# A change to a kernel

A Trainium2 kernel in raw Bass. Each change is traced through the code before it is run; then its result is given, and at the end why.

## The inputs

The reference program's inputs, by name, type and shape:

~~~text
x: float32 [2, 512, 128]
ctx_1024: float32 [2, 32, 128]
mask_BxSxS2_bf0: bool [2, 512, 32]
mask_BxS2_bf0: bool [2, 32]
mask_Bx1xSxS2_if1: int32 [2, 1, 512, 32]
L0_attn_qkv_w: float32 [384, 128]
L0_attn_qkv_b: float32 [384]
L0_attn_proj_w: float32 [128, 128]
L0_attn_proj_b: float32 [128]
L0_xattn_Wq: float32 [128, 128]
L0_xattn_bq: float32 [128]
L0_xattn_Wk: float32 [128, 128]
L0_xattn_bk: float32 [128]
L0_xattn_Wv: float32 [128, 128]
L0_xattn_bv: float32 [128]
L0_xattn_Wo: float32 [128, 128]
L0_xattn_bo: float32 [128]
L0_ffn_w1: float32 [512, 128]
L0_ffn_b1: float32 [512]
L0_ffn_w2: float32 [128, 512]
L0_ffn_b2: float32 [128]
L1_attn_Wq: float32 [128, 128]
L1_attn_Wk: float32 [128, 128]
L1_attn_Wv: float32 [128, 128]
L1_attn_Wo: float32 [128, 128]
L1_attn_bo: float32 [128]
L1_xattn_Wv: float32 [128, 128]
L1_xattn_Wk: float32 [128, 128]
L1_xattn_Wq: float32 [128, 128]
L1_xattn_Wo: float32 [128, 128]
L1_xattn_bo: float32 [128]
L1_ffn_W1: float32 [512, 128]
L1_ffn_b1: float32 [512]
L1_ffn_W2: float32 [128, 512]
L1_ffn_b2: float32 [128]
~~~

## The kernel

This version passes the check below. Parts that the changes do not touch are left out, as marked.

~~~python
from contextlib import ExitStack
import numpy as np
import concourse.bass as bass
from concourse import mybir
from concourse.alu_op_type import AluOpType as ALU
F32 = mybir.dt.float32
BF16 = mybir.dt.bfloat16
U8 = mybir.dt.uint8
I32 = mybir.dt.int32
ACT = mybir.ActivationFunctionType
AX = mybir.AxisListType
RMAX = bass.bass_isa.ReduceOp.max
RADD = bass.bass_isa.ReduceOp.add
B, S, D, H, S2, F = 2, 512, 128, 16, 32, 512
HD = D // H
P = 128
NT = B * S // P
TB = S // P
T = B * S
FC = F // P
# ... lines 21 to 25 left out
ROUND = 1.5 * 2.0 ** 23
# ... lines 27 to 29 left out
for _n, _w in (("qkv", 384), ("proj", D), ("xq0", D), ("xk0", D), ("xv0", D), ("xo0", D), ("aq", D), ("ak", D),
# ... lines 31 to 33 left out
W_COLS = _c
C_AT = {"bq": 0, "bk": 1, "xbq": 2, "xbk": 3, "b1": 4}
C_COLS = 4 + FC
R_AT = {}
_c = 0
for _n, _w in (("qkv_b", 384), ("xbv", D), ("res0", D), ("res1", D), ("res2", D), ("res3", D), ("res4", D), ("res5", D), ("g_b1", F)):
    R_AT[_n] = (_c, _c + _w)
    _c += _w
R_COLS = _c
K_AT = {}
_c = 0
for _n, _w in (("ident", P), ("headblk", P), ("head16", H), ("pairmask", 2), ("causal", P), ("causalT", P),
               ("blkK", H * S2), ("blkV", 4 * (D + H)), ("rep", H * S2)):
# ... lines 47 to 52 stand in the diff
    def put(name, a):
        k[:, K_AT[name][0]:K_AT[name][1]] = a.reshape(P, -1)
    put("ident", np.eye(P))
    put("headblk", (p[:, None] // HD == p[None, :] // HD))
# ... lines 57 to 59 left out
    put("causal", np.where(p[None, :] > p[:, None], NEG, 0.0))
    put("causalT", np.where(p[:, None] > p[None, :], NEG, 0.0))
    hk = np.arange(H * S2)
    put("blkK", (p[:, None] // HD == hk[None, :] // S2))
    v = np.zeros((P, 4, D + H))
    for j in range(4):
        v[:, j, :D] = (p[None, :] // HD == 4 * j + p[:, None] // S2)
        v[:, j, D:] = (np.arange(H)[None, :] == 4 * j + p[:, None] // S2)
    put("blkV", v)
    put("rep", np.where(p[:, None] < S2, p[:, None] == hk[None, :] % S2, 0.0))
# ... lines 70 to 81 left out
LEAD = 6
def build(nc, x, xT, wT, cols, rows, consts, ctxT, w1, w2, g1, g2, m0, m1, out):
    ctx = ExitStack()
    with ctx:
        def sb(name, shape, dt=F32):
            return ctx.enter_context(nc.sbuf_tensor(name, shape, dt))
        names = {}
        def sem(name):
            if name not in names:
                names[name] = ctx.enter_context(nc.semaphore(name))
            return names[name]
        ps = ctx.enter_context(nc.psum_tensor("ps", [P, 8, 512], F32))
        bounce = nc.dram_tensor("bounce", (2, B, P, 3, S), BF16, kind="Internal").ap()
        def bank(n):
            return ps[:, n, :]
        W = sb("W", [P, W_COLS])
        C = sb("C", [P, C_COLS])
        R = sb("R", [P, R_COLS])
        K = sb("K", [P, K_COLS])
        XTQ = sb("XTQ", [P, 3 * T])
        XT = [XTQ[:, i * T:(i + 1) * T] for i in range(2)]
        QT = XTQ[:, 2 * T:3 * T]
        PE_ = XTQ[:, 0:2 * HEADW].rearrange("p (a n) -> p a n", a=2)
        X = [sb(f"X{i}", [P, NT, D]) for i in range(2)]
# ... lines 106 to 117 left out
        identB = sb("identB", [P, P], BF16)
        causalB = sb("causalB", [P, P], BF16)
        causalTB = sb("causalTB", [P, P], BF16)
        repB = sb("repB", [S2, H * S2], BF16)
        eps1 = sb("eps1", [P, 1])
        HH = sb("HH", [P, FC * T])
# ... lines 124 to 126 left out
        KT, QE, KE = (scratch[:, i * T:(i + 1) * T] for i in range(3))
# ... lines 128 to 134 left out
        HQ = KUall[0][:, 0:FC * T]
# ... lines 136 to 138 left out
        WNAMES = ("w1n", "w2n", "g1n", "g2n")
        WN = {n: KUall[1][:, 2 * F * i:2 * F * (i + 1)].bitcast(F32) for i, n in enumerate(WNAMES)}
        WQ = {n: KUall[1][:, F * (8 + i):F * (9 + i)] for i, n in enumerate(WNAMES)}
        wtmp = KUall[1][:, 12 * F:14 * F].bitcast(F32)
        qsum = sb("qsum", [P, B])
        ksum = sb("ksum", [P, B])
        wden = sb("wden", [P, B, 2, H])
# ... lines 146 to 153 left out
        kvm = sb("kvm", [P, B, D])
        ones = sb("ones", [P, P])
        CT = sb("CT", [P, B * S2])
        CR = sb("CR", [P, B, 4, S2])
# ... lines 158 to 164 stand in the diff
        padf = sb("padf", [S2, B])
        mraw1 = sb("mraw1", [S2, T], I32)
        mf = sb("mf", [S2, T])
        MB = sb("MB", [S2, 2, T], BF16)
# ... lines 169 to 176 left out
        OT = sb("OT", [P, S])
        rz = sb("rz", [P, 2, TB, QUAD])
        WQT = {n: sb(n + "t", [P, F], BF16) for n in WN}
        wam = sb("wam", [P, 8])
        ws = sb("ws", [P, 8])
        winv = sb("winv", [P, 8])
        gsum = sb("gsum", [P, 2])
        gall = sb("gall", [P, 2])
        fs = sb("fs", [P, 16])
        fall = sb("fall", [P, 2])
        HQT = sb("HQT", [P, 2, F], BF16)
        hmax = sb("hmax", [P, 8])
        bq1 = sb("bq1", [P, FC])
        sc1 = sb("sc1", [P, FC])
        isc1 = sb("isc1", [P, FC])
# ... lines 192 to 195 left out
        def w(name):
            return W[:, W_AT[name][0]:W_AT[name][1]]
        def row(name):
            return R[:, R_AT[name][0]:R_AT[name][1]]
        def k(name):
            return K[:, K_AT[name][0]:K_AT[name][1]]
        def tile(t, n=P):
            return slice(t * n, (t + 1) * n)
        def batch(b):
            return slice(b * TB, (b + 1) * TB)
        def heads(a):
            return a.unsqueeze(2).to_broadcast([P, a.shape[1], HD])
        def split(a, n):
            return a.rearrange("p (a b) -> p a b", b=n)
        block = ctx.enter_context(nc.Block())
# ... lines 211 to 223 stand in the diff
                src = a.rearrange("(j p) d -> p j d", p=P) if a.shape[0] == F else a
                dst = split(WN[n][:, :], D) if a.shape[0] == F else WN[n][:, :]
                sp.dma_start(dst, src).then_inc(sem(n + "_loaded"), 16)
            sp.wait_ge(sem("ks_ones"), 1)
            for b in range(B):
                sl = slice(b * S, (b + 1) * S)
                for n, (name, src, dst) in enumerate((("q", QC, QS), ("k", KC, KS))):
                    sp.wait_ge(sem(f"{name}_split"), b + 1)
                    sp.dma_start(bounce[n, b, :, :, :], src[:, :, sl]).then_inc(sem(f"{name}_out{b}"), 16)
                for n, (name, src, dst) in enumerate((("q", QC, QS), ("k", KC, KS))):
                    sp.wait_ge(sem(f"{name}_out{b}"), 16)
                    stored = bounce[n, b, :, :, :].rearrange("(h r) c n -> c r h n", r=16)
                    for at, count, part_q, part_k in STACKS:
                        for i in range(count):
                            part = part_q + i if n == 0 else part_k
                            sp.dma_start(dst[16 * (at + i):16 * (at + i) + 16, :, sl], stored[part, :, :, :]
                                         ).then_inc(sem(f"{name}_stacked{b}"), 16)
            for b in range(B):
                sp.wait_ge(sem(f"ln_applied{b}"), 6)
                sp.dma_start(out[b].rearrange("(t p) d -> p t d", p=P), X[0][:, b * TB:(b + 1) * TB, :]
                             ).then_inc(sem("stored"), 16)
            sp.wait_ge(sem("stored"), 16 * B)
        @block.gpsimd
        def _(pool):
            chain = [0]
            def step(ins):
                chain[0] += 1
                ins.then_inc(sem("pool_step"), 1)
                pool.wait_ge(sem("pool_step"), chain[0])
            nc.gpsimd.memset(half[:, :], -0.5).then_inc(sem("half_set"), 1)
            nc.gpsimd.memset(ones[:, :], 1.0).then_inc(sem("ones_set"), 1)
            nc.gpsimd.memset(NS[:, :, :, :], 0.0).then_inc(sem("ns_cleared"), 1)
# ... lines 256 to 263 stand in the diff
            pool.wait_ge(sem("rows_loaded"), 16)
# ... lines 265 to 274 stand in the diff
            for b in range(B):
                sl = slice(b * S, (b + 1) * S)
                step(nc.gpsimd.tensor_scalar(mf[:, sl], mraw0[:, sl], padf[:, b:b + 1], NEG, ALU.add, ALU.mult))
            step(nc.gpsimd.tensor_copy(MB[:, 0, :], mf[:, :]))
            step(nc.gpsimd.tensor_scalar(mf[:, :], mraw1[:, :], 0.0, -1e20, ALU.is_equal, ALU.mult))
            nc.gpsimd.tensor_copy(MB[:, 1, :], mf[:, :]).then_inc(sem("masks_ready"), 1)
            def ln_pool(l):
                for b in range(B):
                    pool.wait_ge(sem("ln_var"), B * l + b + 1)
                    sl = batch(b)
                    power = nc.gpsimd.tensor_tensor(rstd[:, sl], varp[:, sl], half[:, sl], ALU.pow)
                    if b == 0:
                        step(power)
                        power = nc.gpsimd.tensor_tensor(nbias[:, sl], nmean[:, sl], rstd[:, sl], ALU.mult)
                    power.then_inc(sem("ln_rstd"), 1)
                if l in (0, 2, 3, 4):
                    for b in range(B):
                        pool.wait_ge(sem(f"ln_applied{b}"), l + 1)
# ... lines 293 to 304 stand in the diff
            nc.gpsimd.partition_all_reduce(fall[:, 1:2], fs[:, 1:2], P, RMAX).then_inc(sem("hall_ready"), 1)
            pool.wait_ge(sem("hq_ready"), FC)
            nc.gpsimd.memset(KS[ROWS1:P, :, :], 1.0).then_inc(sem("ks_ones"), 1)
            pool.wait_ge(sem("ks_ones"), 1)
            for l in range(2, 6):
                ln_pool(l)
        @block.scalar
        def _(act):
            def ln_apply(l):
                act.wait_ge(sem("ln_rstd"), B * l + 1)
                for t in range(TB):
# ... lines 316 to 321 stand in the diff
            def att_copy(l, b):
                act.wait_ge(sem("attT_psum"), B * ATTN[l] + b + 1)
                nc.scalar.copy(ATTT[:, b * S:(b + 1) * S], bank(4 + b)).then_inc(sem("attT_ready"), 1)
            def cross(l, n):
                for b in range(B):
                    xt_copy(l, b)
                    act.wait_ge(sem("xq_psum"), B * n + b + 1)
                    nc.scalar.activation(QT[:, b * S:(b + 1) * S], bank(4 + b), ACT.Identity,
                                         bias=C[:, 2:3] if n == 0 else 0.0).then_inc(sem("xq_ready"), 1)
                for t in range(NT):
# ... lines 332 to 336 left out
                    if t == NT - 1:
                        att_copy(l, 0)
                    act.wait_ge(sem("xp_transposed"), NT * n + t + 1)
                    if t >= 2:
# ... lines 341 to 352 stand in the diff
                                     accum_out=qsum[:, b:b + 1])
                nc.scalar.activation(KT[:, b * S:(b + 1) * S], bank(2 * b + 1), ACT.Sigmoid, bias=C[:, 1:2],
                                     accum_out=ksum[:, b:b + 1]).then_inc(sem("fqk_ready"), 1)
            for b in range(B):
# ... lines 357 to 362 stand in the diff
                nc.scalar.activation(fa[:, b, :], ps[:, b, 0:TB * H], ACT.Sigmoid,
                                     bias=eps1[:, 0:1]).then_inc(sem("alloc_ready"), 1)
                act.wait_ge(sem("con_clipped"), b + 1)
                nc.scalar.activation(comp[:, b, :], alloc_in[:, b, :], ACT.Exp).then_inc(sem("comp_ready"), 1)
            att_copy(0, 0)
            att_copy(0, 1)
            ln_apply(0)
# ... lines 370 to 375 stand in the diff
                act.wait_ge(sem("fh_psum"), n + 1)
                nc.scalar.activation(HH[:, j * T + b * S:j * T + (b + 1) * S], bank(n % 4), ACT.Relu,
                                     bias=bq1[:, j:j + 1], scale=sc1[:, j:j + 1]).then_inc(sem("fh_ready"), 1)
            ln_apply(2)
            for b in range(B):
                sl = slice(b * S, (b + 1) * S)
                xt_copy(3, b)
                for n, (name, C3) in enumerate((("q", QC), ("k", KC))):
                    act.wait_ge(sem(f"a{name}_psum"), b + 1)
                    nc.scalar.copy(C3[:, 0, sl], bank(2 * n + b)).then_inc(sem(f"{name}_high"), 1)
                for n, (name, C3) in enumerate((("q", QC), ("k", KC))):
                    act.wait_ge(sem(f"{name}_rest"), b + 1)
                    nc.scalar.copy(C3[:, 1, sl], rest[:, n, :]).then_inc(sem(f"{name}_middle"), 1)
            for n in range(LEAD - 1, NH + LEAD + 1):
                c = n - LEAD
                g = (c + 1) // QUAD
                if (c + 1) % QUAD == 0 and g < NH // QUAD:
# ... lines 393 to 395 left out
                    nc.scalar.copy(QS[ROWS1:ROWS2, r:r + QUAD // 2, b * S:(b + 1) * S],
                                   split(bank(6 + g % 2).bitcast(BF16), S)[ROWS1:ROWS2, :, :]
                                   ).then_inc(sem("negmT_ready"), 1)
                if 0 <= c < NH:
# ... lines 400 to 402 left out
                    nc.scalar.activation(PE_[:, c % 2, :], ps[:, 3:6, :].rearrange("p a b -> p (a b)")[:, 0:HEADW],
                                         ACT.Exp, scale=SCALE).then_inc(sem("aexp_ready"), 1)
                if c >= QUAD and c % QUAD == 0:
# ... lines 406 to 409 left out
                    nc.scalar.copy(OT[:, :], bank(6 + g % 2)).then_inc(sem("o_ready"), 1)
# ... lines 411 to 415 left out
            nc.scalar.copy(XQT[:, :], bank(4).bitcast(BF16)).then_inc(sem("gxT_ready"), 1)
            for t in range(NT + LAG):
                if t < NT:
                    act.wait_ge(sem("gh_biased"), t + 1)
                    sl = HH[:, t * F:(t + 1) * F]
                    nc.scalar.activation(sl, sl, ACT.Gelu).then_inc(sem("gh_ready"), 1)
                if t >= LAG:
# ... lines 423 to 426 left out
                    nc.scalar.copy(HQT[:, u % 2, :], bank(4 + u % 2).bitcast(BF16)[:, 0:F]).then_inc(sem("ghT_ready"), 1)
            ln_apply(5)
        @block.vector
        def _(dve):
            chain = [0]
            def step(ins):
                chain[0] += 1
                ins.then_inc(sem("dve_step"), 1)
                dve.wait_ge(sem("dve_step"), chain[0])
            def layer_norm(l, residual):
                for b in range(B):
# ... lines 438 to 444 left out
                    sl = batch(b)
                    if b == 0:
                        nc.vector.tensor_scalar(nmean[:, sl], mv[:, sl, 0], -1.0, None, ALU.mult)
                    nc.vector.tensor_scalar(varp[:, sl], mv[:, sl, 1], 1e-5, None, ALU.add).then_inc(sem("ln_var"), 1)
                dve.wait_ge(sem("ln_rstd"), B * l + 2)
                for t in range(TB, NT):
                    last = nc.vector.tensor_scalar(X[(l + 1) % 2][:, t, :], RES[:, t, :], mv[:, t, 0:1], rstd[:, t:t + 1],
                                                   ALU.subtract, ALU.mult)
                last.then_inc(sem("ln_applied1"), 1)
            def attn_residual(l, order):
                def residual(b):
                    dve.wait_ge(sem("y_psum"), B * l + b + 1)
                    dve.wait_ge(sem("xb_ready"), B * order + b + 1)
                    step(nc.vector.tensor_tensor(RES[:, batch(b), :], split(bank(4 + b), D), XB[:, batch(b), :], ALU.add))
                return residual
            def cross(l, n):
                for t in range(NT + 3):
                    if t < NT:
                        dve.wait_ge(sem("xs_psum"), NT * n + t + 1)
                        s3 = split(bank(t % 2), S2)
                        step(nc.vector.tensor_reduce(xmax[:, t, :], s3, AX.X, ALU.max))
                        if t >= 2:
                            dve.wait_ge(sem("xp_ready"), NT * n + t - 1)
                        nc.vector.tensor_tensor(SS[:, t % 2, :, :], s3, xmax[:, t, :].unsqueeze(2).to_broadcast([P, H, S2]),
                                                ALU.subtract).then_inc(sem("xs_shifted"), 1)
                    if t >= 3:
# ... lines 471 to 473 left out
                        step(nc.vector.reciprocal(xz[:, u % 2, :], o[:, D:D + H]))
                        if n == 0:
                            step(nc.vector.tensor_scalar(xv[:, u % 2, :], xmax[:, u, :], NEG / 2, None, ALU.is_gt))
# ... lines 477 to 520 stand in the diff
                nc.vector.tensor_scalar(QE[:, sl], QT[:, sl], 1e-6, None, ALU.add)
                nc.vector.tensor_scalar(KE[:, sl], KT[:, sl], 1e-6, None, ALU.add)
                nc.vector.tensor_scalar(wden[:, b, 0, :], k("head16"), ksum[:, b:b + 1], None, ALU.mult)
                step(nc.vector.tensor_scalar(wden[:, b, 1, :], k("head16"), qsum[:, b:b + 1], None, ALU.mult))
                nc.vector.scalar_tensor_tensor(wden[:, b, :, :], k("head16").unsqueeze(1).to_broadcast([P, 2, H]), 1e-6,
                                               wden[:, b, :, :], ALU.mult, ALU.add).then_inc(sem("wden_ready"), 1)
            for b in range(B):
# ... lines 528 to 533 stand in the diff
                    step(nc.vector.tensor_tensor(wcon[:, b, a, :], ps[:, 2 + b, tile(a, H)], k("head16"), ALU.mult))
                    step(nc.vector.tensor_reduce(sums[:, b, a:a + 1], wcon[:, b, a, :], AX.X, ALU.add))
                    step(nc.vector.tensor_scalar(sums[:, b, a:a + 1], sums[:, b, a:a + 1], 1e-6, None, ALU.add))
                    last = nc.vector.tensor_scalar(wcon[:, b, a, :], k("head16"), sums[:, b, a:a + 1], None, ALU.mult)
# ... lines 538 to 543 stand in the diff
                nc.vector.tensor_scalar(alloc_in[:, b, :], alloc_in[:, b, :], -1.0, None, ALU.max).then_inc(sem("con_clipped"), 1)
            for b in range(B):
                dve.wait_ge(sem("comp_ready"), b + 1)
                v = QKV[:, b * TB:(b + 1) * TB, 2 * D:3 * D]
# ... lines 548 to 553 stand in the diff
                step(nc.vector.reciprocal(zr[:, b, :], ps[:, 4 + b, D:D + H]))
                dve.wait_ge(sem("alloc_ready"), b + 1)
# ... lines 556 to 585 stand in the diff
            nc.vector.tensor_copy(fs[:, 2:3], fs[:, 0:1]).then_inc(sem("xmax_ready"), 1)
            dve.wait_ge(sem("xall_ready"), 1)
            step(nc.vector.tensor_scalar(fs[:, 4:5], fall[:, 0:1], 1e-8, 1.0 / 255.0, ALU.max, ALU.mult))
            step(nc.vector.reciprocal(fs[:, 5:6], fs[:, 4:5]))
            dve.wait_ge(sem("xT_ready"), B * 1 + 2)
            step(nc.vector.tensor_scalar(xqf[:, :], XT[0][:, :], fs[:, 5:6], 0.0, ALU.mult, ALU.max))
            nc.vector.tensor_scalar(XQT[:, :], xqf[:, :], ROUND, ROUND, ALU.add, ALU.subtract).then_inc(sem("xint_ready"), 1)
            step(nc.vector.tensor_scalar(sc1[:, :], ws[:, 0:FC], fs[:, 4:5], None, ALU.mult))
            step(nc.vector.reciprocal(isc1[:, :], sc1[:, :]))
            step(nc.vector.tensor_tensor(bq1[:, :], C[:, 4:4 + FC], isc1[:, :], ALU.mult))
            step(nc.vector.tensor_scalar(bq1[:, :], bq1[:, :], ROUND, ROUND, ALU.add, ALU.subtract))
            nc.vector.tensor_tensor(bq1[:, :], bq1[:, :], sc1[:, :], ALU.mult).then_inc(sem("f1_scales"), 1)
            for n in range(FC * B):
                j, b = n // B, n % B
                dve.wait_ge(sem("fh_ready"), n + 1)
                last = nc.vector.tensor_reduce(hmax[:, n:n + 1], HH[:, j * T + b * S:j * T + (b + 1) * S], AX.X, ALU.max)
            step(last)
            step(nc.vector.tensor_reduce(fs[:, 1:2], hmax[:, :], AX.X, ALU.max))
# ... lines 604 to 606 left out
            step(nc.vector.reciprocal(fs[:, 7:8], fs[:, 6:7]))
            for j in range(FC):
                sl = slice(j * T, (j + 1) * T)
                step(nc.vector.tensor_scalar(HH[:, sl], HH[:, sl], fs[:, 7:8], ROUND, ALU.mult, ALU.add))
                nc.vector.tensor_scalar(HQ[:, sl], HH[:, sl], ROUND, 255.0, ALU.subtract, ALU.min).then_inc(sem("hq_ready"), 1)
            dve.wait_ge(sem("srow_psum"), 1)
            step(nc.vector.tensor_scalar(srow[:, :], ps[:, 4, 0:D], fs[:, 6:7], None, ALU.mult))
            step(nc.vector.reciprocal(irow[:, :], srow[:, :]))
            step(nc.vector.tensor_tensor(brow[:, :], row("res2"), irow[:, :], ALU.mult))
            step(nc.vector.tensor_scalar(brow[:, :], brow[:, :], ROUND, ROUND, ALU.add, ALU.subtract))
            step(nc.vector.tensor_tensor(brow[:, :], brow[:, :], srow[:, :], ALU.mult))
            step(nc.vector.tensor_tensor(XB[:, :, :], X[0][:, :, :], brow[:, :].unsqueeze(1).to_broadcast([P, NT, D]), ALU.add))
            def ffn_residual(b):
                dve.wait_ge(sem("y_psum"), B * 2 + b + 1)
                step(nc.vector.tensor_tensor(RES[:, batch(b), :], split(bank(6 + b), D),
                                             srow[:, :].unsqueeze(1).to_broadcast([P, TB, D]), ALU.mult))
                step(nc.vector.tensor_tensor(RES[:, batch(b), :], RES[:, batch(b), :], XB[:, batch(b), :], ALU.add))
            layer_norm(2, ffn_residual)
            for b in range(B):
                sl = slice(b * S, (b + 1) * S)
                for n, (name, C3) in enumerate((("q", QC), ("k", KC))):
# ... lines 628 to 632 left out
                    nc.vector.tensor_tensor(rest[:, n, :], bank(2 * n + b), C3[:, 0, sl], ALU.subtract
# ... lines 634 to 639 left out
            for b in range(B):
                dve.wait_ge(sem("av_psum"), b + 1)
                nc.vector.tensor_copy(VA[:, b * TB:(b + 1) * TB, :, 0:HD].rearrange("p t h d -> p (t h) d"),
                                      split(bank(6 + b), HD)).then_inc(sem("va_ready"), 1)
            def mask_keys(b):
                sl = slice(b * S, (b + 1) * S)
# ... lines 646 to 651 left out
            def head_maxima(n):
                b, h = n // H, n % H
                dve.wait_ge(sem("s_psum"), n + 1)
                at = 3 * (n % 2) if n < LEAD else 0
# ... lines 656 to 660 left out
            def split_maxima(g):
# ... lines 662 to 668 left out
                nc.vector.tensor_tensor(low, nrest[:, :, :], middle, ALU.subtract).then_inc(sem("ns_ready"), 1)
# ... lines 670 to 701 left out
            nc.vector.tensor_scalar(XQ[:, :], xqf[:, :], ROUND, 127.0, ALU.subtract, ALU.min).then_inc(sem("gx_ready"), 1)
            for pair in range(NT // 2 + 1):
                if pair < NT // 2:
                    for t in (2 * pair, 2 * pair + 1):
                        dve.wait_ge(sem("gh_psum"), t + 1)
                        nc.vector.scalar_tensor_tensor(HH[:, t * F:(t + 1) * F], bank(t % 4), tsc[:, 0, t:t + 1], row("g_b1"),
                                                       ALU.mult, ALU.add).then_inc(sem("gh_biased"), 1)
# ... lines 709 to 731 left out
        def _(pe):
            mm = nc.tensor.matmul
# ... lines 734 to 741 left out
                    last = nc.tensor.transpose(bank(4 + b)[:, tile(i)], ATT[:, b * TB + i, :], k("ident"))
# ... lines 743 to 753 left out
            def transpose_x(l, b):
                pe.wait_ge(sem(f"ln_applied{b}"), l)
                for i in range(TB):
                    last = nc.tensor.transpose(bank(4 + b)[:, tile(i)], X[l % 2][:, b * TB + i, :], k("ident"))
                last.then_inc(sem("xT_psum"), 1)
            def queries(l, n, b):
                transpose_x(l, b)
                pe.wait_ge(sem("xT_ready"), B * (l - 1) + b + 1)
                project(bank(4 + b), f"xq{n}", XT[l % 2], b).then_inc(sem("xq_psum"), 1)
            def cross(l, n):
                queries(l, n, 0)
                pe.wait_ge(sem("xq_ready"), B * n + 1)
                for t in range(NT + 2):
                    if t < NT:
                        if t >= 2:
                            pe.wait_ge(sem("xs_shifted"), NT * n + t - 1)
                        mm(bank(t % 2), QT[:, tile(t)], KB[:, n, t // TB, :, :].rearrange("p h k -> p (h k)"),
                           start=True, stop=False)
                        mm(bank(t % 2), MB[:, n, tile(t)], repB[:, :], start=False, stop=True).then_inc(sem("xs_psum"), 1)
# ... lines 773 to 778 left out
                    if 1 <= t <= NT:
# ... lines 780 to 783 left out
                        for j in range(4):
                            last = nc.tensor.transpose(bank(2 + u % 2)[:, tile(j)], PP[:, u % 2, tile(j)], k("ident"))
# ... lines 786 to 788 left out
                    if t >= 2:
# ... lines 790 to 792 left out
                            pe.wait_ge(sem("att_ready"), NT * TILED[l] + u - 1)
                        for j in range(4):
                            last = mm(bank(6 + u % 2)[:, 0:D + H], PT[:, u % 2, tile(j)], VB[:, n, u // TB, j, :],
                                      start=(j == 0), stop=(j == 3))
# ... lines 797 to 802 stand in the diff
                mm(ps[:, 7, n * 64:n * 64 + 64], w(f"xk{n}"), CT[:, :], start=True, stop=True).then_inc(sem("xk_psum"), 1)
            pe.wait_ge(sem("ctxrep_ready"), 1)
            for n in range(2):
# ... lines 806 to 831 stand in the diff
                for a, (lo, d) in enumerate(((D, 1), (0, 0))):
                    for i in range(TB):
                        last = mm(ps[:, 2 + b, tile(a, H)], QKV[:, b * TB + i, lo:lo + D], den[:, b, d, tile(i, H)],
                                  start=(i == 0), stop=(i == TB - 1))
                last.then_inc(sem("sum_psum"), 1)
            pe.wait_ge(sem("den_ready"), 2)
            for b in range(B):
                pe.wait_ge(sem("wcon_ready"), b + 1)
                for a, src in enumerate((QE, KE)):
                    for i in range(TB):
                        last = mm(ps[:, (b, 2 + b)[a], tile(i, H)], src[:, tile(b * TB + i)], wcon[:, b, a, :], start=True, stop=True)
                last.then_inc(sem("con_psum"), 1)
            pe.wait_ge(sem("qkv_biased"), NT)
            pe.wait_ge(sem("ones_set"), 1)
            for b in range(B):
                pe.wait_ge(sem("vcomp_ready"), b + 1)
                for i in range(TB):
                    mm(ps[:, 4 + b, 0:D], QKV[:, b * TB + i, D:2 * D], QKV[:, b * TB + i, 2 * D:3 * D],
                       start=(i == 0), stop=(i == TB - 1))
                for i in range(TB):
                    last = mm(ps[:, 4 + b, D:D + H], ones[:, :], comp[:, b, tile(i, H)], start=(i == 0), stop=(i == TB - 1))
                last.then_inc(sem("kv_psum"), 1)
            pe.wait_ge(sem("alloc_ready"), 2)
            for b in range(B):
                pe.wait_ge(sem("kvm_ready"), b + 1)
                for i in range(TB):
                    last = mm(bank(b)[:, tile(i)], QT[:, tile(b * TB + i)], kvm[:, b, :], start=True, stop=True)
# ... lines 859 to 878 stand in the diff
            mm(ps[:, 4, 0:D], ws[:, FC:FC + 1].to_broadcast([P, P]), k("ident"), start=True, stop=True).then_inc(sem("srow_psum"), 1)
            pe.wait_ge(sem("hq_ready"), FC)
            for b in range(B):
                for i in range(TB):
                    t = b * TB + i
                    for j in range(FC):
                        last = mm(bank(6 + b)[:, tile(i)], HQ[:, j * T + t * P:j * T + (t + 1) * P], WQT["w2n"][:, tile(j)],
                                  start=(j == 0), stop=(j == FC - 1))
                last.then_inc(sem("y_psum"), 1)
            for b in range(B):
                transpose_x(3, b)
                pe.wait_ge(sem("xT_ready"), B * 2 + b + 1)
                project(bank(b), "aq", XT[1], b).then_inc(sem("aq_psum"), 1)
                project(bank(2 + b), "ak", XT[1], b).then_inc(sem("ak_psum"), 1)
                for i in range(TB):
                    last = mm(bank(6 + b)[:, tile(i)], XT[1][:, tile(b * TB + i)], w("av"), start=True, stop=True)
# ... lines 895 to 900 left out
            def first_pass(n):
# ... lines 902 to 906 left out
                at = 3 * (n % 2) if n < LEAD else 0
                flat = ps[:, at:at + 3, :].rearrange("p a b -> p (a b)")
                for i in (3, 2, 0, 1):
                    o = flat[:, COL1[i]:COL1[i] + P * (i + 1)]
                    mm(o, QS[0:ROWS1, r, tile(t0 + i)], KU[u][0:ROWS1, r, t0 * P:(t0 + i + 1) * P], start=True, stop=True)
                    last = mm(o[:, i * P:(i + 1) * P], identB[:, :], causalB[:, :], start=False, stop=True,
                              skip_group_check=True)
                last.then_inc(sem("s_psum"), 1)
            def transpose_maxima(g):
# ... lines 916 to 919 left out
                for r in range(QUAD // 2):
                    for t in range(TB):
                        last = nc.tensor.transpose(split(bank(6 + g % 2).bitcast(BF16), S)[ROWS1:ROWS2, r, tile(t)],
                                                   NS[:, b * TB + t, h + 2 * r:h + 2 * r + 2, :].rearrange("p u c -> p (u c)"),
                                                   identB[:, :])
# ... lines 925 to 953 left out
                    last = nc.tensor.transpose(bank(6 + g % 2)[:, tile(t)], OT[:, tile(t)], k("ident"))
# ... lines 955 to 977 left out
            for t in range(NT + LAG + 1):
                if t < NT:
                    if t >= 4:
                        pe.wait_ge(sem("gh_biased"), t - 3)
                    mm(bank(t % 4), XQT[:, tile(t)], WQT["g1n"][:, :], start=True, stop=True).then_inc(sem("gh_psum"), 1)
# ... lines 983 to 995 left out
                        last = mm(bank(6 + u // TB)[:, tile(u % TB)], HQT[:, u % 2, tile(j)], WQT["g2n"][:, tile(j)],
                                  start=(j == 0), stop=(j == FC - 1))
                    last.then_inc(sem("gy_psum"), 1)
def kernel(**inputs):
# ... lines 1000 to 1004 left out
    qkv_b = a["L0_attn_qkv_b"]
    cols = np.stack([qkv_b[0:D], qkv_b[D:2 * D], a["L0_xattn_bq"], a["L0_xattn_bk"]]
                    + [a["L0_ffn_b1"][j * P:(j + 1) * P] for j in range(FC)], axis=1)
    rows = np.concatenate([qkv_b, a["L0_xattn_bv"], a["L0_attn_proj_b"], a["L0_xattn_bo"], a["L0_ffn_b2"],
# ... lines 1009 to 1032 left out
~~~

## The check

Each version is built for the chip and then run in the instruction-level simulator with its race detector on. The run must end, and the outputs must be finite and agree with the reference within bounds. A version can fail by a data race, a semaphore race, a deadlock, NaN or inf, wrong values, a read of memory that it has not written, or a refusal by the build. The simulator fills memory that was never written with NaN and refuses most reads of bytes that still belong to an earlier tile.

## Change 1, to the kernel above

~~~diff
--- before.py
+++ after.py
@@ -47,6 +47,8 @@
     K_AT[_n] = (_c, _c + _w)
     _c += _w
 K_COLS = _c
+K_FIRST = K_AT["causal"][0]
+QKV_W = 3 * D
 def constants():
     k = np.zeros((P, K_COLS), np.float32)
     p = np.arange(P)
@@ -158,7 +160,7 @@
         xk = sb("xk", [P, 2, B * S2])
         KB = sb("KB", [P, 2, B, H, S2])
         VB = sb("VB", [P, 2, B, 4, D + H])
-        vrow = sb("vrow", [P, D])
+        vrow = sb("vrow", [P, B, D])
         mwords = sb("mwords", [S2, (T + 4) // 4], I32)
         mraw0 = mwords[:, :].bitcast(U8)[:, 0:T]
         mpad = mwords[:, :].bitcast(U8)[:, T:T + B]
@@ -211,13 +213,15 @@
         @block.sync
         def _(sp):
             sp.dma_start(XT[0][:, :], xT).then_inc(sem("xT_loaded"), 16)
-            sp.dma_start(w("qkv"), wT[:, 0:384]).then_inc(sem("qkv_loaded"), 16)
+            sp.dma_start(w("qkv"), wT[:, 0:QKV_W]).then_inc(sem("qkv_loaded"), 16)
             sp.dma_start(C[:, :], cols).then_inc(sem("cols_loaded"), 16)
-            sp.dma_start(R[:, :], rows.partition_broadcast(P)).then_inc(sem("rows_loaded"), 16)
-            sp.dma_start(K[:, :], consts).then_inc(sem("consts_loaded"), 16)
+            sp.dma_start(row("qkv_b"), rows[0:QKV_W].partition_broadcast(P)).then_inc(sem("qkvb_loaded"), 16)
+            sp.dma_start(K[:, 0:K_FIRST], consts[:, 0:K_FIRST]).then_inc(sem("consts0_loaded"), 16)
             sp.dma_start(X[0][:, :, :], x.rearrange("b (t p) d -> p (b t) d", p=P)).then_inc(sem("x_loaded"), 16)
-            sp.dma_start(W[:, 384:W_COLS], wT[:, 384:W_COLS]).then_inc(sem("w_loaded"), 16)
+            sp.dma_start(W[:, QKV_W:W_COLS], wT[:, QKV_W:W_COLS]).then_inc(sem("w_loaded"), 16)
             sp.dma_start(CT[:, :], ctxT).then_inc(sem("ctx_loaded"), 16)
+            sp.dma_start(R[:, QKV_W:R_COLS], rows[QKV_W:R_COLS].partition_broadcast(P)).then_inc(sem("rows_loaded"), 16)
+            sp.dma_start(K[:, K_FIRST:K_COLS], consts[:, K_FIRST:K_COLS]).then_inc(sem("consts_loaded"), 16)
             sp.dma_start(mwords[:, :], m0).then_inc(sem("m0_loaded"), 16)
             sp.dma_start(mraw1[:, :], m1).then_inc(sem("m1_loaded"), 16)
             for n, a in (("w1n", w1), ("w2n", w2), ("g1n", g1), ("g2n", g2)):
@@ -256,8 +260,13 @@
             nc.gpsimd.memset(eps1[:, :], 1e-6).then_inc(sem("eps_set"), 1)
             step(nc.gpsimd.memset(VA[:, :, :, :], 0.0))
             nc.gpsimd.memset(VA[:, :, :, HD:HD + 1], 1.0).then_inc(sem("va_ones"), 1)
+            pool.wait_ge(sem("consts0_loaded"), 16)
+            nc.gpsimd.tensor_copy(identB[:, :], k("ident")).then_inc(sem("identB_ready"), 1)
+            pool.wait_ge(sem("ctx_loaded"), 16)
+            for b in range(B):
+                last = nc.gpsimd.tensor_copy(CR[:, b, :, :], CT[:, tile(b, S2)].unsqueeze(1).to_broadcast([P, 4, S2]))
+            last.then_inc(sem("ctxrep_ready"), 1)
             pool.wait_ge(sem("consts_loaded"), 16)
-            nc.gpsimd.tensor_copy(identB[:, :], k("ident")).then_inc(sem("identB_ready"), 1)
             nc.gpsimd.tensor_copy(causalB[:, :], k("causal"))
             nc.gpsimd.tensor_copy(causalTB[:, :], k("causalT")).then_inc(sem("causal_ready"), 1)
             nc.gpsimd.tensor_copy(repB[:, :], k("rep")[0:S2, :]).then_inc(sem("rep_ready"), 1)
@@ -265,10 +274,6 @@
             pool.wait_ge(sem("x_loaded"), 16)
             nc.gpsimd.tensor_tensor(XB[:, :, :], X[0][:, :, :], row("res0").unsqueeze(1).to_broadcast([P, NT, D]),
                                     ALU.add).then_inc(sem("xb_ready"), B)
-            pool.wait_ge(sem("ctx_loaded"), 16)
-            for b in range(B):
-                last = nc.gpsimd.tensor_copy(CR[:, b, :, :], CT[:, tile(b, S2)].unsqueeze(1).to_broadcast([P, 4, S2]))
-            last.then_inc(sem("ctxrep_ready"), 1)
             pool.wait_ge(sem("m0_loaded"), 16)
             pool.wait_ge(sem("m1_loaded"), 16)
             step(nc.gpsimd.tensor_copy(padf[:, :], mpad[:, :]))
@@ -293,12 +298,28 @@
                         nc.gpsimd.tensor_tensor(XB[:, batch(b), :], X[(l + 1) % 2][:, batch(b), :],
                                                 row(f"res{l + 1}").unsqueeze(1).to_broadcast([P, TB, D]),
                                                 ALU.add).then_inc(sem("xb_ready"), 1)
-            pool.wait_ge(sem("half_set"), 1)
-            ln_pool(0)
-            ln_pool(1)
+            def integers(n, g, scales, ternary):
+                for j in range(scales):
+                    sl = slice(j * F // scales, (j + 1) * F // scales)
+                    last = nc.gpsimd.tensor_scalar(wtmp[:, sl], WN[g][:, sl], winv[:, n + j:n + j + 1], ROUND, ALU.mult, ALU.add)
+                step(last)
+                if ternary:
+                    step(nc.gpsimd.tensor_scalar(wtmp[:, :], wtmp[:, :], ROUND + 1.0, ROUND - 1.0, ALU.min, ALU.max))
+                nc.gpsimd.tensor_scalar(WQ[g][:, :], wtmp[:, :], ROUND, None, ALU.subtract).then_inc(sem(g + "_quantised"), 1)
+                pool.wait_ge(sem(g + "_quantised"), 1)
             for n in range(2):
                 pool.wait_ge(sem("gabs_ready"), n + 1)
                 nc.gpsimd.partition_all_reduce(gall[:, n:n + 1], gsum[:, n:n + 1], P, RADD).then_inc(sem("gall_ready"), 1)
+            pool.wait_ge(sem("half_set"), 1)
+            for n, g, scales in ((0, "w1n", FC), (FC, "w2n", 1)):
+                pool.wait_ge(sem(g + "_scaled"), 1)
+                integers(n, g, scales, False)
+            ln_pool(0)
+            pool.wait_ge(sem("g1n_scaled"), 1)
+            integers(5, "g1n", 1, True)
+            pool.wait_ge(sem("g2n_scaled"), 1)
+            integers(6, "g2n", 1, True)
+            ln_pool(1)
             pool.wait_ge(sem("xmax_ready"), 1)
             nc.gpsimd.partition_all_reduce(fall[:, 0:1], fs[:, 0:1], P, RMAX).then_inc(sem("xall_ready"), 1)
             pool.wait_ge(sem("hmax_ready"), 1)
@@ -316,6 +337,10 @@
                     last = nc.scalar.activation(X[(l + 1) % 2][:, t, :], RES[:, t, :], ACT.Identity,
                                                 bias=nbias[:, t:t + 1], scale=rstd[:, t:t + 1])
                 last.then_inc(sem("ln_applied0"), 1)
+            def weights_copy(first):
+                for n in (first, first + 1):
+                    act.wait_ge(sem("wT_psum"), n + 1)
+                    nc.scalar.copy(WQT[WNAMES[n]][:, :], bank(n).bitcast(BF16)[:, 0:F]).then_inc(sem("wT_ready"), 1)
             def xt_copy(l, b):
                 act.wait_ge(sem("xT_psum"), B * (l - 1) + b + 1)
                 nc.scalar.copy(XT[l % 2][:, b * S:(b + 1) * S], bank(4 + b)).then_inc(sem("xT_ready"), 1)
@@ -341,12 +366,10 @@
                         act.wait_ge(sem("xo_psum"), NT * n + t - 1)
                     nc.scalar.copy(PT[:, t % 2, :], bank(2 + t % 2)).then_inc(sem("xpT_ready"), 1)
                 att_copy(l, 1)
+                if l == 1:
+                    weights_copy(0)
                 ln_apply(l)
             act.wait_ge(sem("cols_loaded"), 16)
-            for n in range(2):
-                act.wait_ge(sem("xk_psum"), 2)
-                nc.scalar.activation(xk[:, n, :], ps[:, 7, n * 64:n * 64 + 64], ACT.Identity,
-                                     bias=C[:, 3:4] if n == 0 else 0.0).then_inc(sem("xk_ready"), 1)
             for b in range(B):
                 act.wait_ge(sem("fq_psum"), b + 1)
                 nc.scalar.activation(QT[:, b * S:(b + 1) * S], bank(2 * b), ACT.Sigmoid, bias=C[:, 0:1],
@@ -357,6 +380,10 @@
                 act.wait_ge(sem("qkv_biased"), TB * (b + 1))
                 sl = QKV[:, b * TB:(b + 1) * TB, 0:2 * D]
                 nc.scalar.activation(sl, sl, ACT.Sigmoid).then_inc(sem("fqk_tok"), 1)
+            for n in range(2):
+                act.wait_ge(sem("xk_psum"), 2)
+                nc.scalar.activation(xk[:, n, :], ps[:, 7, n * 64:n * 64 + 64], ACT.Identity,
+                                     bias=C[:, 3:4] if n == 0 else 0.0).then_inc(sem("xk_ready"), 1)
             act.wait_ge(sem("eps_set"), 1)
             for b in range(B):
                 act.wait_ge(sem("con_psum"), b + 1)
@@ -370,6 +397,7 @@
             cross(1, 0)
             xt_copy(2, 0)
             xt_copy(2, 1)
+            weights_copy(2)
             act.wait_ge(sem("f1_scales"), 1)
             for n in range(FC * B):
                 j, b = n // B, n % B
@@ -477,44 +505,49 @@
                             step(nc.vector.tensor_tensor(xz[:, u % 2, :], xz[:, u % 2, :], xv[:, u % 2, :], ALU.mult))
                         nc.vector.tensor_tensor(split(ATT[:, u, :], HD), split(o[:, 0:D], HD), heads(xz[:, u % 2, :]),
                                                 ALU.mult).then_inc(sem("att_ready"), 1)
-            def quantise_int8(n, by_chunk, at):
+            def int8_scales(n, by_chunk, at):
                 dve.wait_ge(sem(n + "_loaded"), 16)
-                if by_chunk:
-                    step(nc.vector.tensor_reduce(wam[:, at:at + FC], split(WN[n][:, :], D), AX.X, ALU.max,
-                                                 apply_absolute_value=True))
-                    c = FC
-                else:
-                    step(nc.vector.tensor_reduce(wam[:, at:at + 1], WN[n][:, :], AX.X, ALU.max, apply_absolute_value=True))
-                    c = 1
+                c = FC if by_chunk else 1
+                step(nc.vector.tensor_reduce(wam[:, at:at + c], split(WN[n][:, :], F // c), AX.X, ALU.max,
+                                             apply_absolute_value=True))
                 step(nc.vector.tensor_scalar(ws[:, at:at + c], wam[:, at:at + c], 1e-8, 1.0 / 127.0, ALU.max, ALU.mult))
-                step(nc.vector.reciprocal(winv[:, at:at + c], ws[:, at:at + c]))
-                for j in range(c):
-                    sl = slice(j * F // c, (j + 1) * F // c)
-                    step(nc.vector.tensor_scalar(wtmp[:, sl], WN[n][:, sl], winv[:, at + j:at + j + 1], ROUND, ALU.mult, ALU.add))
-                nc.vector.tensor_scalar(WQ[n][:, :], wtmp[:, :], ROUND, None, ALU.subtract).then_inc(sem(n + "_quantised"), 1)
-            dve.wait_ge(sem("consts_loaded"), 16)
-            dve.wait_ge(sem("rows_loaded"), 16)
-            for n in range(2):
-                dve.wait_ge(sem("xk_ready"), n + 1)
-                for b in range(B):
-                    last = nc.vector.tensor_tensor(KB[:, n, b, :, :], split(k("blkK"), S2),
-                                                   xk[:, n, tile(b, S2)].unsqueeze(1).to_broadcast([P, H, S2]), ALU.mult)
-                last.then_inc(sem("kb_ready"), 1)
-            for n in range(2):
+                nc.vector.reciprocal(winv[:, at:at + c], ws[:, at:at + c]).then_inc(sem(n + "_scaled"), 1)
+            def ternary_sums():
+                for n, g in enumerate(("g1n", "g2n")):
+                    dve.wait_ge(sem(g + "_loaded"), 16)
+                    nc.vector.tensor_reduce(gsum[:, n:n + 1], WN[g][:, :], AX.X, ALU.add, apply_absolute_value=True
+                                            ).then_inc(sem("gabs_ready"), 1)
+            def ternary_scales():
+                for n, g in enumerate(("g1n", "g2n")):
+                    dve.wait_ge(sem("gall_ready"), n + 1)
+                    step(nc.vector.tensor_scalar(ws[:, 5 + n:6 + n], gall[:, n:n + 1], 1.0 / (F * D), 1e-5, ALU.mult, ALU.max))
+                    nc.vector.reciprocal(winv[:, 5 + n:6 + n], ws[:, 5 + n:6 + n]).then_inc(sem(g + "_scaled"), 1)
+            def block_keys():
+                dve.wait_ge(sem("consts_loaded"), 16)
+                for n in range(2):
+                    dve.wait_ge(sem("xk_ready"), n + 1)
+                    for b in range(B):
+                        last = nc.vector.tensor_tensor(KB[:, n, b, :, :], split(k("blkK"), S2),
+                                                       xk[:, n, tile(b, S2)].unsqueeze(1).to_broadcast([P, H, S2]), ALU.mult)
+                    last.then_inc(sem("kb_ready"), 1)
+            def block_values(n):
+                dve.wait_ge(sem("rows_loaded"), 16)
                 for b in range(B):
                     dve.wait_ge(sem("xv_psum"), 2 * B)
                     src = ps[:, 6, tile(2 * n + b)]
                     if n == 0:
-                        step(nc.vector.tensor_tensor(vrow[:, :], src, row("xbv"), ALU.add))
+                        step(nc.vector.tensor_tensor(vrow[:, b, :], src, row("xbv"), ALU.add))
                     else:
-                        step(nc.vector.tensor_copy(vrow[:, :], src))
+                        step(nc.vector.tensor_copy(vrow[:, b, :], src))
                     blk = split(k("blkV"), D + H)
-                    step(nc.vector.tensor_tensor(VB[:, n, b, :, 0:D], blk[:, :, 0:D],
-                                                 vrow[:, :].unsqueeze(1).to_broadcast([P, 4, D]), ALU.mult))
+                    nc.vector.tensor_tensor(VB[:, n, b, :, 0:D], blk[:, :, 0:D],
+                                            vrow[:, b, :].unsqueeze(1).to_broadcast([P, 4, D]), ALU.mult)
                     nc.vector.tensor_copy(VB[:, n, b, :, D:D + H], blk[:, :, D:D + H]).then_inc(sem("vb_ready"), 1)
+            dve.wait_ge(sem("qkvb_loaded"), 16)
             for t in range(NT):
                 dve.wait_ge(sem("qkv_psum"), t + 1)
                 nc.vector.tensor_tensor(QKV[:, t, :], ps[:, 4 + t % 4, 0:3 * D], row("qkv_b"), ALU.add).then_inc(sem("qkv_biased"), 1)
+            dve.wait_ge(sem("consts0_loaded"), 16)
             for b in range(B):
                 dve.wait_ge(sem("fqk_ready"), b + 1)
                 sl = slice(b * S, (b + 1) * S)
@@ -528,6 +561,7 @@
                 dve.wait_ge(sem("den_psum"), b + 1)
                 nc.vector.reciprocal(den[:, b, :, :], ps[:, b, 0:2 * TB * H].rearrange("p (a c) -> p a c", a=2)
                                      ).then_inc(sem("den_ready"), 1)
+            block_keys()
             for b in range(B):
                 dve.wait_ge(sem("sum_psum"), b + 1)
                 for a in range(2):
@@ -538,6 +572,9 @@
                     if a == 0:
                         step(last)
                 last.then_inc(sem("wcon_ready"), 1)
+                if b == 0:
+                    ternary_sums()
+            block_values(0)
             for b in range(B):
                 dve.wait_ge(sem("con_psum"), b + 1)
                 step(nc.vector.tensor_scalar(alloc_in[:, b, :], ps[:, 2 + b, 0:TB * H], 1e-6, 1.0, ALU.add, ALU.min))
@@ -548,6 +585,8 @@
                 for t in range(TB):
                     last = nc.vector.tensor_tensor(split(v[:, t, :], HD), split(v[:, t, :], HD), heads(comp[:, b, tile(t, H)]), ALU.mult)
                 last.then_inc(sem("vcomp_ready"), 1)
+            int8_scales("w1n", True, 0)
+            int8_scales("w2n", False, FC)
             for b in range(B):
                 dve.wait_ge(sem("kv_psum"), b + 1)
                 nc.vector.tensor_tensor(kvm[:, b, :], ps[:, 4 + b, 0:D], k("headblk"), ALU.mult).then_inc(sem("kvm_ready"), 1)
@@ -556,30 +595,16 @@
                 step(nc.vector.scalar_tensor_tensor(fa[:, b, :], fa[:, b, :], float(S), den[:, b, 0, :], ALU.mult, ALU.mult))
                 step(nc.vector.tensor_tensor(split(fa[:, b, :], H), split(fa[:, b, :], H),
                                              zr[:, b, :].unsqueeze(1).to_broadcast([P, TB, H]), ALU.mult))
+                if b == 0:
+                    block_values(1)
             for b in range(B):
                 dve.wait_ge(sem("fo_psum"), b + 1)
                 nc.vector.tensor_tensor(ATT[:, b * TB:(b + 1) * TB, :].rearrange("p t (h d) -> p (t h) d", d=HD),
                                         split(bank(b), HD), heads(fa[:, b, :]), ALU.mult).then_inc(sem("att_ready"), TB)
+            ternary_scales()
             layer_norm(0, attn_residual(0, 0))
             cross(1, 0)
             layer_norm(1, attn_residual(1, 1))
-            quantise_int8("w1n", True, 0)
-            quantise_int8("w2n", False, FC)
-            for n, g in enumerate(("g1n", "g2n")):
-                dve.wait_ge(sem(g + "_loaded"), 16)
-                nc.vector.tensor_reduce(gsum[:, n:n + 1], WN[g][:, :], AX.X, ALU.add, apply_absolute_value=True
-                                        ).then_inc(sem("gabs_ready"), 1)
-            for n, g in enumerate(("g1n", "g2n")):
-                dve.wait_ge(sem("gall_ready"), n + 1)
-                step(nc.vector.tensor_scalar(ws[:, 5 + n:6 + n], gall[:, n:n + 1], 1.0 / (F * D), 1e-5, ALU.mult, ALU.max))
-                step(nc.vector.reciprocal(winv[:, 5 + n:6 + n], ws[:, 5 + n:6 + n]))
-                step(nc.vector.tensor_scalar(wtmp[:, :], WN[g][:, :], winv[:, 5 + n:6 + n], 1.0, ALU.mult, ALU.min))
-                step(nc.vector.tensor_scalar(wtmp[:, :], wtmp[:, :], -1.0, ROUND, ALU.max, ALU.add))
-                step(nc.vector.tensor_scalar(WQ[g][:, :], wtmp[:, :], ROUND, None, ALU.subtract))
-                nc.vector.tensor_copy(WQ[g][:, 0:2], WQ[g][:, 0:2]).then_inc(sem(g + "_quantised"), 1)
-            for n, g in enumerate(("w1n", "w2n", "g1n", "g2n")):
-                dve.wait_ge(sem("wT_psum"), n + 1)
-                nc.vector.tensor_copy(WQT[g][:, :], bank(n).bitcast(BF16)[:, 0:F]).then_inc(sem("wT_ready"), 1)
             dve.wait_ge(sem("ln_applied0"), 2)
             dve.wait_ge(sem("ln_applied1"), 2)
             step(nc.vector.tensor_reduce(fs[:, 0:1], X[0][:, :, :], AX.XY, ALU.max))
@@ -797,6 +822,25 @@
                         last.then_inc(sem("xo_psum"), 1)
                 transpose_att(l, 1)
                 project_out(l, 1)
+            pe.wait_ge(sem("xT_loaded"), 16)
+            pe.wait_ge(sem("qkv_loaded"), 16)
+            for b in range(B):
+                mm(bank(2 * b), w("qkv")[:, 0:D], XT[0][:, b * S:(b + 1) * S], start=True, stop=True)
+                mm(bank(2 * b + 1), w("qkv")[:, D:2 * D], XT[0][:, b * S:(b + 1) * S], start=True, stop=True
+                   ).then_inc(sem("fq_psum"), 1)
+            for t in range(NT):
+                if t >= 4:
+                    pe.wait_ge(sem("qkv_biased"), t - 3)
+                mm(ps[:, 4 + t % 4, 0:3 * D], XT[0][:, tile(t)], w("qkv"), start=True, stop=True).then_inc(sem("qkv_psum"), 1)
+            pe.wait_ge(sem("fqk_ready"), 2)
+            for b in range(B):
+                pe.wait_ge(sem("wden_ready"), b + 1)
+                for a, src in enumerate((QE, KE)):
+                    for i in range(TB):
+                        last = mm(ps[:, b, (a * TB + i) * H:(a * TB + i + 1) * H], src[:, tile(b * TB + i)], wden[:, b, a, :],
+                                  start=True, stop=True)
+                last.then_inc(sem("den_psum"), 1)
+            pe.wait_ge(sem("qkv_biased"), NT)
             pe.wait_ge(sem("w_loaded"), 16)
             pe.wait_ge(sem("ctx_loaded"), 16)
             for n in range(2):
@@ -806,26 +850,6 @@
                 for b in range(B):
                     mm(ps[:, 6, tile(2 * n + b)], CR[:, b, :, :].rearrange("p a k -> p (a k)"), w(f"xv{n}"),
                        start=True, stop=True).then_inc(sem("xv_psum"), 1)
-            pe.wait_ge(sem("xT_loaded"), 16)
-            pe.wait_ge(sem("qkv_loaded"), 16)
-            for b in range(B):
-                mm(bank(2 * b), w("qkv")[:, 0:D], XT[0][:, b * S:(b + 1) * S], start=True, stop=True)
-                mm(bank(2 * b + 1), w("qkv")[:, D:2 * D], XT[0][:, b * S:(b + 1) * S], start=True, stop=True
-                   ).then_inc(sem("fq_psum"), 1)
-            pe.wait_ge(sem("xk_ready"), 2)
-            pe.wait_ge(sem("vb_ready"), 4)
-            for t in range(NT):
-                if t >= 4:
-                    pe.wait_ge(sem("qkv_biased"), t - 3)
-                mm(ps[:, 4 + t % 4, 0:3 * D], XT[0][:, tile(t)], w("qkv"), start=True, stop=True).then_inc(sem("qkv_psum"), 1)
-            pe.wait_ge(sem("fqk_ready"), 2)
-            for b in range(B):
-                pe.wait_ge(sem("wden_ready"), b + 1)
-                for a, src in enumerate((QE, KE)):
-                    for i in range(TB):
-                        last = mm(ps[:, b, (a * TB + i) * H:(a * TB + i + 1) * H], src[:, tile(b * TB + i)], wden[:, b, a, :],
-                                  start=True, stop=True)
-                last.then_inc(sem("den_psum"), 1)
             for b in range(B):
                 pe.wait_ge(sem("den_ready"), b + 1)
                 pe.wait_ge(sem("fqk_tok"), b + 1)
@@ -859,20 +883,23 @@
                 last.then_inc(sem("fo_psum"), 1)
             attention_tail(0)
             pe.wait_ge(sem("kb_ready"), 2)
+            pe.wait_ge(sem("vb_ready"), 2 * B)
             pe.wait_ge(sem("masks_ready"), 1)
             cross(1, 0)
-            transpose_x(2, 0)
-            transpose_x(2, 1)
             pe.wait_ge(sem("identB_ready"), 1)
             for n, g in enumerate(("w1n", "w2n", "g1n", "g2n")):
                 pe.wait_ge(sem(g + "_quantised"), 1)
                 for j in range(FC):
                     last = nc.tensor.transpose(bank(n).bitcast(BF16)[:, tile(j)], WQ[g][:, tile(j)], identB[:, :])
                 last.then_inc(sem("wT_psum"), 1)
-            pe.wait_ge(sem("wT_ready"), 4)
+            transpose_x(2, 0)
+            transpose_x(2, 1)
+            pe.wait_ge(sem("wT_ready"), 2)
             pe.wait_ge(sem("xint_ready"), 1)
             for n in range(FC * B):
                 j, b = n // B, n % B
+                if n == 2:
+                    pe.wait_ge(sem("wT_ready"), 4)
                 if n >= 4:
                     pe.wait_ge(sem("fh_ready"), n - 3)
                 mm(bank(n % 4), WQT["w1n"][:, tile(j)], XQT[:, b * S:(b + 1) * S], start=True, stop=True).then_inc(sem("fh_psum"), 1)
~~~

### Trace

1. The diff, hunk by hunk.
 - Constants: `K_FIRST`, `QKV_W` = 384. `vrow` grows from [P, D] to [P, B, D], 512 bytes per partition more.
 - SP: `R` and `K` loads split in two; new semaphores `qkvb_loaded`, `consts0_loaded`.
 - Pool: `identB` and `CR` copies earlier; new `integers` using `wtmp`, `WN`, `WQ`, `winv`; all-reduces of `gsum` before `ln_pool(0)`.
 - ACT: `weights_copy` (banks 0-3 to `WQT`), `xk` copies later.
 - DVE: `int8_scales`, `ternary_sums`, `ternary_scales`, `block_keys`, `block_values` spread through layer 0; new `*_scaled`.
 - PE: `xk`/`xv` matmuls (banks 7, 6) after the `den` matmuls; weight transposes before `transpose_x(2, ...)`; waits on `wT_ready` split 2 and 4.

2. Split loads. `R_AT` starts with `qkv_b` at 0:384, so the two `R` DMAs cover 0:384 and 384:R_COLS. `K_AT` runs ident 0:128, headblk 128:256, head16 256:272, pairmask 272:274, causal from 274. `consts_loaded` is no longer raised by the DMA that loads columns 0:274, and the Trainium skill's DMA page says two DMAs through the same engine are not ordered. Readers: Pool copies `k("ident")` after `consts0_loaded`; DVE waits `consts0_loaded` before the first `k("head16")`, and `headblk` comes later on DVE. PE's first printed use of `k("ident")` transposes `ATT`, which DVE produced after that wait. `blkK` and `blkV` follow `consts_loaded` in `block_keys()`. `row("xbv")` follows `rows_loaded`. Pool reads `res0` after `rows_loaded`. All closed.

3. PE front, banks. fq matmuls write banks 0-3, qkv writes 4 + t%4 for t = 0..7, with t = 4 waiting `qkv_biased` 1 and t = 7 waiting 4. den writes banks 0 and 1 after `fqk_ready` 2, so ACT has read banks 0-3. Could `xk` in bank 7 or `xv` in bank 6 hit a bias add still reading t = 6 or 7? `pe.wait_ge(sem("qkv_biased"), NT)` stands before them. ACT reads bank 7 only after `xk_psum` 2, both writes done; DVE reads bank 6 only after `xv_psum` 4. The n=1 `start=True` in bank 7 clears bits, not the finished n=0 data.

4. How long do banks 6 and 7 stay in use? DVE reads bank 6 in `block_values(1)`, after the b = 0 `fa` step. PE meanwhile writes 2+b (sum), b and 2+b (con), 4+b (kv), b (fo), and the printed tail lines use 4+b. The next use of 6/7 is in `cross(1, 0)`, behind `kb_ready` 2 and `vb_ready` 2*B = 4. `vb_ready` gets 2 from n=0 and 2 from n=1, so all four reads are done. `kb_ready` implies `xk_ready` 2. Closed.

5. `block_values` drops a step between the multiply into `VB[..., 0:D]` and the copy into `VB[..., D:D+H]`. Destinations are disjoint, and DVE is a strict FIFO, so completion of the copy stands behind the multiply. Is `vrow` overwritten early? b=0 and b=1 use separate rows; n=1 rewrites row 0 only after many `step` waits in con, vcomp and kv. The multiply's own input is stepped. Closed.

6. Front-end deadlock search. ACT: fq, `qkv_biased` 4 and 8, then `xk_psum` 2, then `con_psum`. DVE: bias adds, wden, den, then `xk_ready`, then `sum_psum`. PE: den, `qkv_biased` 8, xk, `ctxrep_ready`, xv, then `den_ready` and `fqk_tok`. Both are produced before anything that waits on PE's sum. Pool's `CR` copies need only DMAs. No cycle. `ternary_sums()` after wcon b = 0 waits only on loads that SP issues without a wait.

7. Pool order: masks, `gabs_ready` 1 and 2, `w1n_scaled`, `w2n_scaled`, `ln_pool(0)`, `g1n_scaled`, `g2n_scaled`, `ln_pool(1)`. DVE issues gabs in wcon, the int8 scales after `vcomp_ready`, and `ternary_scales()` before `layer_norm(0, ...)`, whose `ln_rstd` wait needs Pool. Pool needs nothing from `layer_norm(0)` to produce `gall_ready`. `vcomp` needs comp from ACT, which needs con; none of that needs Pool past its setup. No cycle.

8. `integers` data. w1n: j = 0..3 reads `winv[0..3]` over 128-column slices; w2n reads 4, g1n 5, g2n 6, matching the columns DVE writes. Only the last of four multiplies is stepped: can the subtract read slices 0-2 too soon? The GPSIMD page has each core finish its share of N before N+1 and completion join all eight, so the last completion covers the others. The wait on `g + "_quantised"` holds `wtmp` before its reuse. `WN` reads follow `*_scaled`, itself after DVE's loaded wait.

9. Is the arithmetic equal? The ternary clamp now follows rounding. `ROUND` = 12582912, and ROUND ± 1 are exact in fp32 at spacing 1. Round then clamp gives the same -1, 0, 1 as clamp then round. The int8 path is the same formula. `split(WN[n], F // c)` is [P,4,128] or [P,1,512]; outputs have 4 and 1 columns. All operands are in SBUF, legal for Pool.

10. Transposes into banks 0-3 no longer follow `transpose_x(2, ...)`, whose `ln_applied` waits had ordered them. Is DVE still reading xs of t = 6 (bank 0) or t = 7 (bank 1)? `cross` transposes `PP` of u = 7, which ACT builds from `SS` after `xs_shifted`; that increment is on the last DVE read of bank 1. The exact PE and ACT waits there are left out, but ACT's `att_copy(l, 1)` data needs attention from tiles 4 to 7. Banks 2/3 are read by ACT into `PT`, and the xo matmuls consume `PT`, so those reads precede the end of `cross`. Closed by data flow.

11. ACT copies. `weights_copy(0)` stands after `att_copy(l, 1)`, so PE's `project_out(l, 1)` is not held. It needs `wT_psum` 1 and 2, gated by w1n/w2n quantised, before `ln_pool(0)`. PE then needs g1n and g2n, made by Pool after layer 0 is applied and before `ln_pool(1)`. Then `ln_apply(1)`, `transpose_x(2, b)`, `xt_copy(2, b)`, `weights_copy(2)`. No step there needs `ln_rstd` of layer 1 before Pool can give it.

12. FFN reuse. fh n=0,1 write banks 0,1 after `wT_ready` 2; n=2,3 write banks 2,3 after `wT_ready` 4; n≥4 waits `fh_ready` n-3. `xint_ready` needs `xT_ready` 4, given before `weights_copy(2)`. `WQT["w2n"]` is read after 4. `ws[:, FC]` reaches PE through `w2n_scaled` and Pool. Closed.

13. `WQ` and `wtmp` in `KUall[1]` are now written during layers 0 and 1. Whether a cross buffer shares those columns is in left-out lines. The printed tensors there show no overlap, and `WN` already occupies 0:8F from the start.

14. Weighing: no cycle, uncovered bank or wrong scale index was found. The riskiest new access is PE's transpose into bank 0/1 directly after `cross(1, 0)`; it is closed by the chain `xs_shifted`, `PP`, `PT`, `ATT`. What remains is unseen aliasing of `KUall[1]`. The forecast is a pass.

Verdict before the run: it passes the check (chance of passing: 83 in 100).

### Result

The version passed the check.

## Why change 1 passed

A near version failed with a data race:

~~~text
RaceCondition: Single-core race (core 0)
WRITE(KU1) without proper synchronization with prior op READ(KU1) which is Pool instruction #33, but this WRITE is only synchronized with Pool instructions through #32.
Prior Instruction I-155 :  PL TensorScalarPtr wait:S[pool_step]>=7 out=[dt.bfloat16@KU1_set+4096:[[8192, 128], [1, 512]]] in=[dt.float32@KU1_set+3072:[[4096, 128], [1, 512]], 12582912] op0=AluOpType.subtract reverse0=False op1=AluOpType.bypass reverse1=False apply_transpose=False is_tensor_scalar_addr=False is_scalar_tensor_tensor=False is_tensor_tensor_scan=False negate_second_output=False  update:S[w1n_quantised]++1
[cut]
~~~

From that version to this one:

~~~diff
--- before.py
+++ after.py
@@ -307,4 +307,5 @@
                     step(nc.gpsimd.tensor_scalar(wtmp[:, :], wtmp[:, :], ROUND + 1.0, ROUND - 1.0, ALU.min, ALU.max))
                 nc.gpsimd.tensor_scalar(WQ[g][:, :], wtmp[:, :], ROUND, None, ALU.subtract).then_inc(sem(g + "_quantised"), 1)
+                pool.wait_ge(sem(g + "_quantised"), 1)
             for n in range(2):
                 pool.wait_ge(sem("gabs_ready"), n + 1)
@@ -883,4 +884,5 @@
             attention_tail(0)
             pe.wait_ge(sem("kb_ready"), 2)
+            pe.wait_ge(sem("vb_ready"), 2 * B)
             pe.wait_ge(sem("masks_ready"), 1)
             cross(1, 0)
@@ -894,8 +896,9 @@
             transpose_x(2, 1)
             pe.wait_ge(sem("wT_ready"), 2)
-            pe.wait_ge(sem("vb_ready"), 2 * B)
             pe.wait_ge(sem("xint_ready"), 1)
             for n in range(FC * B):
                 j, b = n // B, n % B
+                if n == 2:
+                    pe.wait_ge(sem("wT_ready"), 4)
                 if n >= 4:
                     pe.wait_ge(sem("fh_ready"), n - 3)
~~~

The most exposed place is the reuse of `wtmp` on Pool. For w1n, `integers` ends with a subtract that reads `wtmp` and writes `WQ[g]`. Its increment goes to `g + "_quantised"`, not to `pool_step`. The next call multiplies w2n into the same `wtmp`; between the two, Pool otherwise waits only for `w2n_scaled`, which DVE raises without regard to that subtract. In the passing version `pool.wait_ge(sem(g + "_quantised"), 1)` makes Pool wait for the read to complete.

The near version lacked that line. Its message names I-155, the subtract with input at float32 offset 3072, byte 12288, which is bf16 column 12F, the start of `wtmp`. Its update is `w1n_quantised`. The write that is unordered after it is likely the first w2n multiply; the message does not print it. It was ordered only through Pool #32, one short of the read at #33.

The rule comes from the message: program order on Pool does not count as completion of an earlier read. The old DVE code had no wait after that subtract either, but w2n's reduce, scale and reciprocal each went through `step` on the in-order DVE queue before `wtmp` was written again.

On a chip both instructions start at partition 0, so each core would finish its own share first; this pair is likely harmless there (not run).

The trace in hindsight. The forecast was right. Step 8 decided it: it quotes the wait on `g + "_quantised"` as holding `wtmp` before its reuse, exactly the access in the near message. One detail in step 5 is false: the `vcomp` loop has no `step` call. The waits before row 0 of `vrow` is rewritten come from the con loop, `int8_scales` and the kv loop, so the step's conclusion stands. Step 14 ranked the PE transposes into banks 0 and 1 as riskiest, while the near run failed at `wtmp`; that ranking was a judgement. Step 13 left open a hidden alias of `KUall[1]`, and step 4 and step 10 leaned partly on left-out lines of `attention_tail` and `cross`; the pass settles these for the simulator only.

To carry over. When work with a shared scratch buffer moves to Pool, check that the last reader of each round has its completion awaited before the next round writes the buffer, even when both are on the same queue. A semaphore raised for another engine orders nothing on Pool unless Pool waits for it, directly or through a later increment of an engine that waited for it.
